# A change to a kernel

A Trainium2 kernel in raw Bass. Each change is traced through the code before it is run; then its result is given, and at the end why.

## The inputs

From the reference program:

~~~python
kernel_name = 'mk_adaln_d1_jaxref_r8_271a69'
~~~

The reference program's inputs, by name, type and shape:

~~~text
L0_attn_y_all: float32 [1, 2048, 128]
L0_attn_Wq: float32 [128, 128]
L0_attn_bq: float32 [128]
L0_attn_Wk: float32 [128, 128]
L0_attn_bk: float32 [128]
L0_attn_Wv: float32 [128, 128]
L0_attn_bv: float32 [128]
L0_attn_Wo: float32 [128, 128]
L0_attn_bo: float32 [128]
L0_ffn_w_router: float32 [128, 16]
L0_ffn_b_router: float32 [16]
L0_ffn_w1: float32 [512, 128]
L0_ffn_b1: float32 [512]
L0_ffn_w2: float32 [128, 512]
L0_ffn_b2: float32 [128]
L0_c: float32 [1, 128]
L0_wmod: float32 [128, 768]
~~~

## The kernel

This version passes the check below. Parts that the changes do not touch are left out, as marked.

~~~python
from contextlib import ExitStack
import concourse.bass as bass
from concourse import mybir
ALU = mybir.AluOpType
ACT = mybir.ActivationFunctionType
AX = mybir.AxisListType
F32 = mybir.dt.float32
F32R = mybir.dt.float32r
BF16 = mybir.dt.bfloat16
P = 128
GT = 4
GW = GT * P
# ... lines 13 to 19 stand in the diff
VECTOR_SPLITS = ()
SCALAR_NORMS = (2, 3, 4, 5, 6, 7)
VECTOR_HALVES = ()
HIDES_FROM = 1
ONE_TURNS = (1, 2, 3)
SWUNG = (0, 1, 2)
UNDER = -87.33
# ... lines 27 to 33 stand in the diff
s26 w23 s27 s28 m0 s29 w24 n5 o2 s30 s31 h1 s32 r1 w25 w26 w27 h2 s33 w28 s34 w29 m1 w30 h3 n6 s35 s36 s37 r2
s38 w31 w32 w33 h4 w34 w35 w36 s39 m2 w37 w38 w39 h5 d0 o3 d1 d2 d3 h6 h7 d4 h8 d5 h9 d6 n7 d7 h10 r3 d8 h11 d9
# ... lines 36 to 54 stand in the diff
def adaln_attention_sparse_ffn(nc, x_in, wq_in, bq_in, wk_in, bk_in, wv_in, bv_in, wo_in, bo_in,
                               wr_in, br_in, w1_in, b1_in, w2_in, b2_in, c_in, wmod_in, out):
    _, T, D = x_in.shape
    HID = w1_in.shape[0]
    NBLK = wr_in.shape[1]
# ... lines 60 to 62 left out
    NG = T // GW
    NH = HID // P
    PADS = 8 - TOPK
    KEYS = NBLK + PADS
    PER = P // NBLK
    QSCALE = float(D) ** -0.5
    assert D == P and wq_in.shape[1] == P and HID == GW and NG == 4
# ... lines 70 to 94 left out
    def run(plan, steps):
        for word in plan.split():
            steps[word[0]](int(word[1:]))
    with ExitStack() as ctx:
        def sb(name, shape, dt=F32):
            return ctx.enter_context(nc.sbuf_tensor(name, shape, dt))
        def sem(name):
            return ctx.enter_context(nc.semaphore(name))
        bank = [ctx.enter_context(nc.psum_tensor(f"bank{i}", [P, GW], F32)) for i in range(8)]
        score_bank = bank[0:3]
        turn_bank = bank[3:5]
        ctx_bank, norm_bank, proj_bank = bank[5], bank[6], bank[7]
# ... lines 107 to 110 left out
        zt_hi, zt_lo = sb("zt_hi", [P, T], F32R), sb("zt_lo", [P, T], F32R)
# ... lines 112 to 114 left out
        p_full = sb("p_full", [P, 2, GW])
        p_hi, p_lo = sb("p_hi", [P, RING, GW], F32R), sb("p_lo", [P, RING, GW], F32R)
        ctx_sb = sb("ctx_sb", [P, GW])
        hid_full = sb("hid_full", [P, 2, GW])
        hid_hi, hid_lo = sb("hid_hi", [P, NH, GW], F32R), sb("hid_lo", [P, NH, GW], F32R)
        y_sb = sb("y_sb", [P, 2, GW])
        res = sb("res", [P, 2, GW])
# ... lines 122 to 129 stand in the diff
        ga_wide, ga_row = sb("ga_wide", [P, P]), sb("ga_row", [P, P])
        gbb2_wide, gbb2_row = sb("gbb2_wide", [P, P]), sb("gbb2_row", [P, P])
        x_due, hid_last = sb("x_due", [P, 2, P]), sb("hid_last", [P, NH, GW // 2])
        back = sb("back", [P, P + 1])
        w1 = sb("w1", [P, NH, P])
        w1_t = sb("w1_t", [P, HID])
        w2, w2_gated = sb("w2", [P, HID]), sb("w2_gated", [P, HID])
        w1t_hi, w1t_lo = sb("w1t_hi", [P, HID], F32R), sb("w1t_lo", [P, HID], F32R)
        w1_full, w2_full = sb("w1_full", [P, HID]), sb("w2_full", [P, HID])
        w2t_hi, w2t_lo = sb("w2t_hi", [P, HID], F32R), sb("w2t_lo", [P, HID], F32R)
        wr = sb("wr", [P, NBLK])
# ... lines 141 to 150 stand in the diff
        gate, half_sign = sb("gate", [P, 6]), sb("half_sign", [P, 2])
        gbb2 = sb("gbb2", [P, 1])
        ident = sb("ident", [P, P])
        ident_b = sb("ident_b", [P, P], BF16)
# ... lines 155 to 161 stand in the diff
        rstd = sb("rstd", [P, 2, NT])
        neg_mean = sb("neg_mean", [P, 2, NT])
        mean_rstd = sb("mean_rstd", [P, 2, NT])
        cmax = sb("cmax", [P, NT, NG])
        nmax = sb("nmax", [P, NG, 2 * P])
        rden = sb("rden", [P, NT])
        shut_by_tensor = (NG - 1,)
        shut, spread = sb("shut", [P, GW], BF16), sb("spread", [P, P], BF16)
# ... lines 170 to 174 left out
        top8 = sb("top8", [P, GT, 8])
        marked = sb("marked", [P, GT, KEYS])
        chosen = sb("chosen", [P, GT, NBLK, PER], BF16)
# ... lines 178 to 185 stand in the diff
        pads_made = sem("pads_made")
# ... lines 187 to 197 stand in the diff
            sem(n) for n in ("w2_turned", "w2_hi_s", "w2_lo_s", "wr_mm", "wr_full_s", "wr_s"))
        stats, power_s = sem("stats"), sem("power_s")
        xn_by_act, xn_by_dve = sem("xn_by_act"), sem("xn_by_dve")
        nmax_s, score_hid = sem("nmax_s"), sem("score_hid")
        dve_step, pool_step = sem("dve_step"), sem("pool_step")
        xt_mm, nt_hi_s, nt_lo_s, z_tok_s = sem("xt_mm"), sem("nt_hi_s"), sem("nt_lo_s"), sem("z_tok_s")
        q_mm, q_hi_s, q_lo_s = sem("q_mm"), sem("q_hi_s"), sem("q_lo_s")
        turn_mm, turn_out, first_max_mm, first_max = (sem(n) for n in ("turn_mm", "turn_out", "first_max_mm", "first_max"))
        scored, p_hi_s, p_full_s, p_bank_s = sem("scored"), sem("p_hi_s"), sem("p_full_s"), sem("p_bank_s")
        p_lo_pool, p_lo_dve, pv_done = sem("p_lo_pool"), sem("p_lo_dve"), sem("pv_done")
        ctx_out = sem("ctx_out")
        logits_mm, keys_s, chosen_s, chosen_turned, keep_s = (
            sem(n) for n in ("logits_mm", "keys_s", "chosen_s", "chosen_turned", "keep_s"))
        hid_hi_s, hid_lo_dve, hid_lo_pool = (sem(n) for n in ("hid_hi_s", "hid_lo_dve", "hid_lo_pool"))
        y_mm, y_out, y_turned, res_s = (sem(n) for n in ("y_mm", "y_out", "y_turned", "res_s"))
        w2_gated_s, gbb2_mm, gbb2_row_s, x_due_s = (sem(n) for n in ("w2_gated_s", "gbb2_mm", "gbb2_row_s", "x_due_s"))
        hid_last_s, row_mm, row_res_s = sem("hid_last_s"), sem("row_mm"), sem("row_res_s")
        x_tiles = x_in.rearrange("b (g i p) d -> g p (b i) d", p=P, i=GT)
        out_tiles = out.rearrange("b (g i p) d -> g p (b i) d", p=P, i=GT)
        row = lambda v: v.rearrange("(o n) -> o n", o=1)
        def grp(a, g):
            return a[:, g * GW:(g + 1) * GW]
        def tile(a, n):
            return a[:, n * P:(n + 1) * P]
# ... lines 222 to 225 left out
        def norm_rows(n):
            return xn1[:, n] if n < NG else xn2[:, n % 2]
        def norm_half(n, first, second):
            return grp(first if n < NG else second, n % NG)
        def norm_applied(n):
            if n == 0:
                return first_applied, GT
            by_act = scalar_applies(n)
            return xn_by_act if by_act else xn_by_dve, sum(scalar_applies(k) == by_act for k in range(1, n + 1))
# ... lines 235 to 264 left out
        value_cols = norm_bank[:, 0:P]
        back_cols, gate_cols = (norm_bank[:, k * P:(k + 1) * P] for k in (0, 1))
        up_bank, down_bank, router_cols = ctx_bank, ctx_bank, ctx_bank[:, 0:NBLK]
        def first_bank(i):
            return (norm_bank, turn_bank[1])[i]
# ... lines 270 to 286 left out
        def _(sp):
            def load(dst, src, done):
                sp.dma_start(dst, src).then_inc(done, 16)
            def load_column(n, src, done):
                load(cols[:, n:n + 1], src.rearrange("(p o) -> p o", o=1), done)
            def load_x(g):
                load(tokens(x, g), x_tiles[g], x_in_s[g])
            def load_bias(n, src, done):
                load(bias_pad[0:1, n, :], row(src), done)
            for i in range(2):
                load(x[:, 2 * i:2 * i + 2, :], x_tiles[0][:, 2 * i:2 * i + 2, :], x_in_s[0] if i else x_first_s)
            load(wk[:], wk_in, wk_in_s)
            sp.wait_ge(pads_made, 1)
            load_bias(BQ, bq_in, bias_qk_in_s)
            load_bias(BK, bk_in, bias_qk_in_s)
            load_x(1)
            load(wmod[:, 2 * D:], wmod_in[:, 2 * D:], mod2_in_s)
            load(w1[:], w1_in.rearrange("(p m) d -> p m d", p=P), w1_in_s)
            load(wv[:], wv_in, wv_in_s)
# ... lines 306 to 313 stand in the diff
            load(wr[:], wr_in, wr_in_s)
            load(br_row[:], row(br_in), wr_in_s)
            for n in range(NG):
# ... lines 317 to 324 left out
        def _(pool):
# ... lines 326 to 329 left out
            def step(ins):
                ahead(ins)
                pool.wait_ge(pool_step, steps[0])
# ... lines 333 to 349 left out
            def token_halves(g):
                pool.wait_ge(*norm_applied(g))
# ... lines 352 to 354 left out
            def gates():
# ... lines 356 to 360 left out
                pool.tensor_scalar(ga_wide[:], ident[:], 0.0, gate[:, GA:GA + 1], ALU.mult, ALU.add).then_inc(gate_s, 1)
                pool.wait_ge(b2_in_s, 16)
                step(pool.tensor_scalar(gbb2[:], gate[:, GB:GB + 1], cols[:, B2:B2 + 1], None, ALU.mult))
                pool.tensor_scalar(gbb2_wide[:], ident[:], 0.0, gbb2[:], ALU.mult, ALU.add).then_inc(gate_s, 1)
            def prepare(i):
                if i == 0:
                    pool.memset(pow_half[:], -0.5)
                    step(pool.memset(ident[:], 0.0))
                    pool.affine_select(out=ident[:], in_=ident[:], compare_op=ALU.not_equal, fill=1.0, base=0,
                                       pattern=[[-1, P]], channel_multiplier=1).then_inc(ident_made, 1)
                elif i == 6:
                    pool.wait_ge(mod_out, 1)
                    gates()
                elif i == 1:
# ... lines 375 to 383 stand in the diff
                    step(pool.memset(unseen[:], 0.0))
                    pool.affine_select(out=unseen[:], in_=unseen[:], compare_op=ALU.is_ge, fill=FAR, base=0,
                                       pattern=[[1, P]], channel_multiplier=-1).then_inc(unseen_made, 1)
# ... lines 387 to 389 left out
                elif i == 11:
                    pool.wait_ge(wr_full_s, 1)
                    pool.wait_ge(wr_in_s, 32)
                    step(pool.tensor_tensor(wr_full[0:1, :], wr_full[0:1, :], br_row[:], ALU.add))
                    step(pool.tensor_copy(wr_halves[:, 0, :], wr_full[:]))
# ... lines 395 to 399 left out
                elif i == 12:
                    pool.wait_ge(gbb2_row_s, 1)
                    pool.wait_ge(*emptied(f"o{NG - 1}", 1))
# ... lines 403 to 408 stand in the diff
                    step(pool.affine_select(out=spread_full[:], in_=spread_full[:], compare_op=ALU.is_ge, fill=0.0, base=0,
                                            pattern=[[1, P]], channel_multiplier=-PER))
                    step(pool.affine_select(out=spread_full[:], in_=spread_full[:], compare_op=ALU.is_ge, fill=0.0,
                                            base=PER - 1, pattern=[[-1, P]], channel_multiplier=PER))
# ... lines 413 to 423 left out
            run(GPSIMD_PLAN, {"z": prepare, "j": first_half_power, "p": power, "u": token_halves, "l": split, "k": hidden_low})
        @block.scalar
        def _(act):
            act.dma_start(cols[:, C:C + 1], c_in.rearrange("o p -> p o")).then_inc(c_in_s, 16)
            act.dma_start(wmod[:, 0:2 * D], wmod_in[:, 0:2 * D]).then_inc(mod1_in_s, 16)
            act.dma_start(wq[:], wq_in).then_inc(wq_in_s, 16)
            act.wait_ge(warm_made, 1)
            nc.scalar.activation(warm[:, 1:2], warm[:, 0:1], ACT.Exp)
# ... lines 432 to 449 stand in the diff
                elif i == 6:
                    act.wait_ge(w1_turned, 1)
                    nc.scalar.copy(w1_t[:], up_bank[:]).then_inc(w1_t_s, 1)
                elif i == 11:
                    act.wait_ge(mod_out, 1)
                    act.wait_ge(base_made, 1)
                    nc.scalar.activation(lift2[:, 1:], base[:, 1:], ACT.Identity, scale=one_cb[:])
                    nc.scalar.copy(lift2[:, 0:1], mod[:, SB_:SB_ + 1]).then_inc(lift_s, 1)
                elif i == 12:
                    act.wait_ge(wr_mm, 1)
                    nc.scalar.copy(wr_full[:], router_cols).then_inc(wr_full_s, 1)
                elif i == 9:
                    act.wait_ge(w1_mm, 1)
                    nc.scalar.copy(w1_full[:], up_bank[:]).then_inc(w1_full_s, 1)
                elif i == 7:
                    act.wait_ge(w1_bias_s, 1)
                    nc.scalar.copy(w1t_hi[:], w1_full[:]).then_inc(w1_hi_s, 1)
                elif i == 13:
                    act.wait_ge(w2_in_s, 16)
                    act.wait_ge(gate_s, 1)
                    nc.scalar.activation(w2_gated[:], w2[:], ACT.Identity, scale=gate[:, GB:GB + 1]).then_inc(w2_gated_s, 1)
                elif i == 14:
                    act.wait_ge(gbb2_mm, 1)
                    nc.scalar.copy(gbb2_row[:], proj_bank[:, 0:P]).then_inc(gbb2_row_s, 1)
                elif i == 15:
                    store_row(act, 0)
                elif i == 8:
                    act.wait_ge(w2_turned, 1)
                    nc.scalar.copy(w2_full[:], down_bank[:])
                    nc.scalar.copy(w2t_hi[:], down_bank[:]).then_inc(w2_hi_s, 1)
            def apply(n):
                k = n // NG
                act.wait_ge(power_s, n + 1)
                if n == 0 or n == NG:
                    act.wait_ge(ones_made, n // NG + 1)
                elif n >= NG + 2:
                    act.wait_ge(xt_mm, n - 1)
                for i in range(GT):
                    t = n % NG * GT + i
                    last = nc.scalar.activation(norm_rows(n)[:, i, 1:], x[:, t, 1:], ACT.Identity,
                                                bias=mean_rstd[:, k, t:t + 1], scale=rstd[:, k, t:t + 1])
                last.then_inc(xn_by_act, 1)
            def first_high(i):
                half = slice(i * GW // 2, (i + 1) * GW // 2)
                act.wait_ge(xt_mm if i else first_turned, 1)
                nc.scalar.copy(zt_hi[:, half], first_bank(i)[:, 0:GW // 2]).then_inc(nt_hi_s if i else first_hi, 1)
            def norm_high(n):
                act.wait_ge(xt_mm, n + 1)
                nc.scalar.copy(norm_half(n, zt_hi, h_hi), norm_bank[:]).then_inc(nt_hi_s, 1)
            def q_high(g):
                act.wait_ge(q_mm, g + 1)
                nc.scalar.copy(grp(g_hi, g), proj_bank[:]).then_inc(q_hi_s, 1)
            def exps(t):
# ... lines 503 to 510 left out
                if whole(t):
                    nc.scalar.activation(p_last[:], src, ACT.Exp).then_inc(p_hi_s, 1)
                    return
                nc.scalar.activation(p_hi[:, s, w:], src, ACT.Exp).then_inc(p_hi_s, 1)
                if vector_splits(t):
                    nc.scalar.activation(src, src, ACT.Exp).then_inc(p_bank_s, 1)
                else:
# ... lines 518 to 520 left out
                    nc.scalar.activation(p_full[:, n % 2, w:], src, ACT.Exp).then_inc(p_full_s, 1)
            def ctx_copy(g):
# ... lines 523 to 525 left out
                nc.scalar.copy(ctx_sb[:], ctx_bank[:]).then_inc(ctx_out, 1)
            def keep_copy(g):
                act.wait_ge(chosen_turned, g + 1)
                if g in shut_by_tensor:
                    nc.scalar.copy(shut[:], norm_bank[:, 0:GW // 2].bitcast(BF16)).then_inc(keep_s, 1)
                else:
# ... lines 532 to 535 left out
                    nc.scalar.copy(keeps, chose).then_inc(keep_s, 1)
            def hidden(n):
# ... lines 538 to 541 left out
                if by_tensor:
                    half = GW // 2
                    nc.scalar.activation(hid_hi[:, n % NH, 0:half], turned_bank(f"h{n}")[:, 0:half], ACT.Relu).then_inc(hid_hi_s, 1)
                    nc.scalar.activation(hid_last[:, n % NH, :], turned_bank(f"h{n}")[:, half:], ACT.Relu).then_inc(hid_last_s, 1)
                    return
                nc.scalar.copy(hid_hi[:, n % NH, :], hid_full[:, n % 2, :]).then_inc(hid_hi_s, 1)
            def y_copy(n):
                g, part = n, result_part(n)
                act.wait_ge(y_mm, NH * (n + 1))
                if n == 0:
                    act.wait_ge(gate_s, 2)
                elif n >= 2:
                    act.wait_ge(y_turned, g - 1)
                nc.scalar.activation(y_sb[:, g % 2, part], y_bank(n)[:, part], ACT.Identity, bias=gbb2[:]).then_inc(y_out, 1)
# ... lines 556 to 558 left out
        def _(dve):
            steps = [0]
            def step(ins):
                steps[0] += 1
                ins.then_inc(dve_step, 1)
                dve.wait_ge(dve_step, steps[0])
# ... lines 565 to 585 left out
            def first_apply(i):
                dve.wait_ge(power_s if i else first_power, 1)
                if i == 0:
                    dve.wait_ge(ones_made, 1)
                for t in (2 * i, 2 * i + 1):
                    nc.vector.tensor_scalar(norm_rows(0)[:, t, 1:], x[:, t, 1:], mv[:, 0, t, 0:1],
                                            rstd[:, 0, t:t + 1], ALU.subtract, ALU.mult).then_inc(first_applied, 1)
# ... lines 593 to 599 left out
            def first_low(i):
                half = slice(i * GW // 2, (i + 1) * GW // 2)
                dve.wait_ge(nt_hi_s if i else first_hi, 1)
                last = nc.vector.tensor_tensor(zt_lo[:, half], first_bank(i)[:, 0:GW // 2], zt_hi[:, half].bitcast(F32),
                                               ALU.subtract)
                if i:
                    last.then_inc(nt_lo_s, 1)
            def norm_low(n):
                dve.wait_ge(nt_hi_s, n + 1)
                nc.vector.tensor_tensor(norm_half(n, zt_lo, h_lo), norm_bank[:],
                                        norm_half(n, zt_hi, h_hi).bitcast(F32), ALU.subtract).then_inc(nt_lo_s, 1)
            def q_low(g):
                dve.wait_ge(q_hi_s, g + 1)
                nc.vector.tensor_tensor(grp(g_lo, g), proj_bank[:], grp(g_hi, g).bitcast(F32),
                                        ALU.subtract).then_inc(q_lo_s, 1)
            def row_max(k):
# ... lines 616 to 618 left out
                if g == 0:
                    dve.wait_ge(first_max_mm, r + 1)
                    if r == 0:
                        dve.wait_ge(ones_made, 2)
# ... lines 623 to 638 left out
            def shift(g):
                dve.wait_ge(*filled(f"b{g}"))
                dve.wait_ge(q_lo_s, g + 1)
# ... lines 642 to 648 left out
            def hide(t):
# ... lines 650 to 654 left out
                nc.vector.tensor_tensor(later, later, unseen[:], ALU.add).then_inc(score_hid, 1)
# ... lines 656 to 660 left out
            def attention_out(g):
                for half in range(2):
                    src = turned_bank(f"o{g}", half)[:].rearrange("p (i d) -> p i d", i=2)
                    t = g * GT + 2 * half
                    dve.wait_ge(*filled(f"o{g}", half))
# ... lines 666 to 706 left out
            def hidden(n):
# ... lines 708 to 713 left out
                nc.vector.scalar_tensor_tensor(out=hid_full[:, n % 2, :], in0=turned_bank(f"h{n}")[:], scalar=0.0,
                                               in1=grp(keep, g), op0=ALU.max, op1=ALU.mult).then_inc(turn_out, 1)
# ... lines 716 to 727 left out
            def finish(n):
                g, part = n, result_part(n)
                if g >= 2:
                    dve.wait_ge(stored[g - 2], 16)
                dve.wait_ge(y_turned, n + 1)
# ... lines 733 to 749 stand in the diff
                                                   in1=fold_hi[:].bitcast(F32), op0=ALU.mult,
                                                   op1=ALU.subtract).then_inc(fold_lo_s, 1)
                elif i == 5:
                    dve.wait_ge(ga_row_s, 1)
                    nc.vector.tensor_tensor(back[:, 0:P], back_cols, ga_row[:], ALU.mult).then_inc(back_s, 1)
                elif i == 6:
                    dve.wait_ge(w1_full_s, 1)
                    dve.wait_ge(b1_in_s, 16)
# ... lines 758 to 766 stand in the diff
                    dve.wait_ge(x_due_s, 1)
                    dve.wait_ge(stored[NG - 3], 16)
                dve.wait_ge(row_mm, i + 1)
                nc.vector.tensor_tensor(res[:, (NG - 1) % 2, t * P:(t + 1) * P], row_bank(i)[:, 0:P], x_due[:, i, :],
                                        ALU.add).then_inc(row_res_s, 1)
            nc.vector.memset(filler[:], 0.0).then_inc(filler_made, 1)
            nc.vector.memset(warm[:, 0:1], 0.0).then_inc(warm_made, 1)
            nc.vector.memset(xn1[:, :, :, 0:1], 1.0).then_inc(ones_made, 1)
            step(nc.vector.memset(back[:, P:P + 1], 0.0))
            nc.vector.memset(back[0:1, P:P + 1], 1.0)
# ... lines 777 to 788 stand in the diff
        def _(pe):
            mm = nc.tensor.matmul
            def three(dst, w_hi, w_lo, m_hi, m_lo, hi_wait=None, lo_wait=None, start=True, stop=True):
                if hi_wait:
                    pe.wait_ge(*hi_wait)
                mm(dst, w_hi, m_hi, start=start, stop=False)
                mm(dst, w_lo, m_hi, start=False, stop=False)
                if lo_wait:
                    pe.wait_ge(*lo_wait)
                return mm(dst, w_hi, m_lo, start=False, stop=stop)
            def turn_free(word, k=0):
                n = turn_of[word] + k
                if n >= 2:
                    pe.wait_ge(turn_out, n - 1)
# ... lines 803 to 814 stand in the diff
                    elif n == 2:
                        pe.wait_ge(back_s, 1)
                elif n == NG:
                    pe.wait_ge(nt_lo_s, NG)
                    pe.wait_ge(ones_made, 2)
# ... lines 820 to 837 stand in the diff
                g, r, c = chunk_of[k]
                w = chunk_width(g, r, c)
                if g > 0:
                    dst = turned_bank(f"a{k}")
# ... lines 842 to 849 stand in the diff
                last = mm(dst[:, 0:w], tile(g_hi, g * GT + r), zt_hi[:, c * GW:c * GW + w], start=True, stop=not masked)
                if masked:
                    if k == 0:
                        pe.wait_ge(causal_made, 1)
                        pe.wait_ge(copies_made, 1)
                    last = mm(dst[:, w - P:w], ident_b[:], causal[:], start=False, stop=True)
                last.then_inc(turn_mm if g > 0 else first_max_mm, 1)
            def turn_max(g):
                dst = turned_bank(f"b{g}")
# ... lines 859 to 863 left out
                if one_turn(g):
                    last = nc.tensor.transpose(tile(dst, 0), nmax[:, g, 0:P], ident[:])
                else:
                    for r in range(GT):
                        last = nc.tensor.transpose(tile(dst, r), nmax[:, g, Q * r:Q * r + P], ident[:])
                last.then_inc(turn_mm, 1)
            def first_passes(t):
                g, j = tile_of[t]
                w = from_col[t]
                dst = score_bank[t % SCORE_BANKS]
                if t >= SCORE_BANKS:
# ... lines 875 to 882 stand in the diff
                if j == 0:
                    pe.wait_ge(q_hi_s, g + 1)
                    pe.wait_ge(nt_lo_s, g + 1)
                high = g_hi[:, g * GW + w:(g + 1) * GW]
                mm(dst[:, w:], tile(zt_hi, j), high, start=True, stop=False)
                mm(dst[:, w:], tile(zt_lo, j), high, start=False, stop=False)
            def score(t):
                g, j = tile_of[t]
                w = from_col[t]
                dst = score_bank[t % SCORE_BANKS]
                if t not in SCORED_AHEAD:
                    first_passes(t)
                if j == 0:
                    pe.wait_ge(q_lo_s, g + 1)
# ... lines 897 to 902 left out
            def weigh(t):
# ... lines 904 to 913 left out
                if whole(t):
                    pe.wait_ge(p_hi_s, t + 1)
                    mm(ctx_bank[:, w:], norm_rows(g)[:, GT - 1, :], p_last[:], start=False, stop=True).then_inc(pv_done, 1)
                    return
                three(ctx_bank[:, w:], z_hi[:, j, :], z_lo[:, j, :], p_hi[:, s, w:], p_lo[:, s, w:],
                      (p_hi_s, t + 1), split_done(t), start=(j == 0), stop=(j == GT * (g + 1) - 1)).then_inc(pv_done, 1)
# ... lines 920 to 926 stand in the diff
                    turn_free(f"o{g}", half)
                    for i in range(2):
                        last = mm(dst[:, 2 * i * P:2 * i * P + P + 1], tile(ctx_sb, 2 * half + i), back[:],
                                  start=True, stop=True)
                    last.then_inc(turn_mm, 1)
            def router(g):
                halves = wr_halves[:].rearrange("p s e -> p (s e)")
                if g in SWUNG:
                    pe.wait_ge(nt_hi_s, NG + g + 1)
                    pe.wait_ge(nt_lo_s, NG + g + 1)
# ... lines 937 to 939 left out
                    mm(norm_bank[0:Q, :], halves, grp(h_lo, g), start=False, stop=True).then_inc(logits_mm, 1)
                    return
                sums = [sums_bank(g)[:, i * 2 * NBLK:(i + 1) * 2 * NBLK] for i in range(GT)]
                if g == NG - 1:
                    pe.wait_ge(*score_free(TILES - 1))
                    pe.wait_ge(nt_hi_s, NG + g + 1)
                else:
                    pe.wait_ge(nt_lo_s, NG + g + 1)
                for i in range(GT):
                    mm(sums[i], tile(h_hi, g * GT + i), halves, start=(i == 0), stop=False)
                pe.wait_ge(nt_lo_s, NG + g + 1)
# ... lines 951 to 966 left out
            def hidden(n):
                g, m = n // NH, n % NH
                dst = turned_bank(f"h{n}")
# ... lines 970 to 977 left out
                if m == 0:
                    pe.wait_ge(nt_lo_s, NG + g + 1)
# ... lines 980 to 982 left out
            def shut_channels(n):
                pe.wait_ge(keep_s, n // NH + 1)
                mm(turned_bank(f"h{n}")[:], spread[:], shut[:], start=False, stop=True).then_inc(turn_mm, 1)
# ... lines 986 to 991 left out
            def down(n):
                k, m = n // NH, n % NH
                g, part = k, result_part(k)
                if m == 0:
                    if k == 0:
                        pe.wait_ge(w2_lo_s, 1)
                        pe.wait_ge(q_lo_s, NG)
# ... lines 999 to 1006 left out
            def turn_y(n):
# ... lines 1008 to 1015 left out
                for i in range(part.start // P, part.stop // P):
                    last = nc.tensor.transpose(tile(result_bank(n), i), tile(y_sb[:, g % 2], i), ident[:])
                last.then_inc(y_turned, 1)
            def prepare(i):
# ... lines 1020 to 1030 stand in the diff
                    pe.wait_ge(wk_in_s, 16)
                    mm(score_bank[2][:, 0:P], wk[:], lift1[:], start=False, stop=True).then_inc(wqk_mm, 1)
                elif i == 10:
                    pe.wait_ge(ident_made, 1)
                    pe.wait_ge(bias_qk_in_s, 32)
                    mm(score_bank[1][:, 0:P], bias_pad[:, BQ, :], ident[:], start=True, stop=False)
                    mm(score_bank[2][:, 0:P], bias_pad[:, BK, :], ident[:], start=True, stop=False)
                elif i == 2:
                    pe.wait_ge(wqk_t_s, 2)
# ... lines 1040 to 1063 stand in the diff
                    for m in range(NH):
                        last = nc.tensor.transpose(tile(up_bank, m), w1[:, m, :], ident[:])
# ... lines 1066 to 1072 stand in the diff
                    pe.wait_ge(wr_full_s, 1)
                    for m in range(NH):
                        last = nc.tensor.transpose(tile(down_bank, m), dealt(w2_gated[:])[:, m], ident[:])
                    last.then_inc(w2_turned, 1)
# ... lines 1077 to 1094 stand in the diff
        'L0_attn_Wo', 'L0_attn_bo', 'L0_ffn_w_router', 'L0_ffn_b_router', 'L0_ffn_w1', 'L0_ffn_b1', 'L0_ffn_w2',
        'L0_ffn_b2', 'L0_c', 'L0_wmod']
_OUTS = [((1, 2048, 128), 'float32')]
# ... lines 1098 to 1115 left out
~~~

## The check

Each version is built for the chip and then run in the instruction-level simulator with its race detector on. The run must end, and the outputs must be finite and agree with the reference within bounds. A version can fail by a data race, a semaphore race, a deadlock, NaN or inf, wrong values, a read of memory that it has not written, or a refusal by the build. The simulator fills memory that was never written with NaN and refuses most reads of bytes that still belong to an earlier tile. The race detector takes semaphore waits and drains, with what follows from them, as order. Queue order serves between TensorE's matmuls and transposes, except in the row-tile case below; on another engine it does not order a compute instruction's write after an earlier compute instruction's read, whatever the distance. It also counts as data races, when nothing orders them, two engines on one PSUM bank and 32-partition quadrant, reads included; two matmuls from different row tiles of one tiling mode into one bank and quadrant; and two Pool instructions in which different Q7 cores both read or both write the same 16 partitions, the cores being counted from each operand's start partition. A wait on an engine's compute instruction covers its earlier compute instructions. Most reads of SBUF or PSUM bytes last written under another tensor's name are refused, padding included.

## Change 1, to the kernel above

~~~diff
--- before.py
+++ after.py
@@ -13,7 +13,7 @@
 EPS = 1e-5
 FAR = -1e30
 FURTHEST = 3e38
-WAKE = 8
+WAKE = 32
 Q = 32
 RING = 6
 SCORE_BANKS = 3
@@ -27,7 +27,7 @@
 SCORED_AHEAD = (0, 1, 2, 4, 5, 6)
 FIRST_MAXES = ("a0", "a1", "a2", "a3")
 TENSOR_PLAN = """
-i1 i0 i3 z0 i2 z10 z1 n0 z2 z6 z3 q0 z4 z7 a0 a1 a2 a3 n1 p2 p1 p0 b0 q1 s0 s1 a4 a5 z5 s2 a6 s3 a7 n2 w0 a8 a9
+z0 z10 f0 z1 f1 z2 z6 q0 z3 z4 z7 a0 a1 a2 a3 n1 p2 p1 p0 b0 q1 s0 s1 a4 a5 z5 s2 a6 s3 a7 n2 w0 a8 a9
 w1 w2 w3 a10 a11 p4 z9 p6 z8 b1 q2 o0 n3 s4 a12 p5 a13 s5 s6 a14 s7 a15 a16 w4 s8 a17 w5 a18 s9 a19 q3 a20 s10
 a21 w6 a22 s11 a23 w7 a24 w8 b2 w9 a25 w10 s12 a26 s13 a27 s14 w11 s15 a28 a29 w12 s16 o1 s17 s18 s19 a30 a31
 s20 w13 s21 a32 w14 a33 s22 a34 w15 a35 s23 w16 a36 a37 w17 w18 a38 a39 n4 w19 w20 b3 w21 r0 w22 s24 s25 h0 z11
@@ -36,19 +36,19 @@
 d10 m3 y0 h12 v12 h13 v13 y1 d11 h14 v14 h15 v15 d12 d13 y2 d14 d15 t0 y3 t1
 """
 SCALAR_PLAN = """
-z0 z1 j0 j1 z3 z6 z11 q0 z4 n1 z9 a2 q1 e0 z5 e1 e2 n2 e3 c0 z13 z12 a3 z8 q2 e4 n3 e5 e6 e7 e8 q3 e9 e10 e11
+z0 z2 j0 z1 j1 z3 q0 z6 z11 z4 n1 z9 a2 q1 e0 z5 e1 e2 n2 e3 c0 z13 z12 a3 z8 q2 e4 n3 e5 e6 e7 e8 q3 e9 e10 e11
 e12 e13 c1 e14 e15 e16 z7 e17 e18 e19 e20 a4 e21 n4 e22 e23 a5 e24 e25 e26 c2 m0 e27 e28 e29 n5 e30 h0 e31 e32
 a6 h1 e33 m1 e34 n6 e35 e36 e37 z14 h2 h3 e38 e39 c3 h4 m2 h5 y0 h6 h7 a7 h8 n7 h9 y1 h10 m3 h11 h12 h13 y2 h14
 h15 y3 z15
 """
 VECTOR_PLAN = """
-j0 z0 j1 a0 z1 a1 g1 z3 u0 u1 z10 g2 v1 s0 s1 s2 s3 q0 n1 b0 g3 s4 s5 z5 s6 s7 q1 s8 s9 s10 s11 n2 b1 x0 s12 s13
+j0 j1 z1 a0 z2 a1 u0 z3 u1 g1 z10 g2 v1 s0 s1 s2 s3 q0 n1 b0 g3 s4 s5 z5 s6 s7 q1 s8 s9 s10 s11 n2 b1 x0 s12 s13
 s14 q2 s15 s16 n3 s17 i8 s18 s19 i9 s20 s21 i10 s22 s23 s24 i11 b2 s25 z6 s26 s27 q3 s28 s29 g4 x1 g5 s30 i20
 s31 s32 s33 s34 s35 i21 s36 s37 i22 s38 s39 n4 i23 b3 m0 c0 h0 x2 n5 g6 h1 m1 c1 n6 i36 h2 h3 i37 m2 i38 c2 i39
 h4 h5 x3 g7 h6 h7 h8 h9 n7 h10 m3 c3 h11 f0 k12 k13 f1 k14 k15 f2 f3 t0 t1
 """
 GPSIMD_PLAN = """
-z0 z1 z4 j0 j1 u0 p1 z7 p2 z6 z8 l0 l1 l2 p3 u1 z11 u2 l4 l5 l6 l7 l8 l9 z10 l10 l12 l13 l14 l15 l16 l17 l18 p4
+z0 z1 j0 j1 z4 u0 p1 z7 p2 z6 z8 l0 l1 l2 z13 p3 u1 z11 u2 l4 l5 l6 l7 l8 l9 z10 l10 l12 l13 l14 l15 l16 l17 l18 p4
 l19 l20 l21 p5 l22 z9 u3 l24 l25 l26 l27 l28 l29 l30 p6 l31 k0 l32 l33 k1 l34 l35 l36 k2 l37 l38 k3 k4 k5 p7 k6
 k7 k8 k9 k10 k11 z12
 """
@@ -122,8 +122,9 @@
         future, unseen = sb("future", [P, GW]), sb("unseen", [P, P])
         wq, wk, wv, wo = (sb(n, [P, P]) for n in ("wq", "wk", "wv", "wo"))
         wq_t, wk_t, wv_t = (sb(n, [P, P]) for n in ("wq_t", "wk_t", "wv_t"))
-        bias_pad = sb("bias_pad", [P, 4, P])
+        bias_pad = sb("bias_pad", [P, 2, P])
         b1_row, br_row = sb("b1_row", [1, HID]), sb("br_row", [1, NBLK])
+        bo_row, bo_gated = sb("bo_row", [1, P]), sb("bo_gated", [1, P])
         base = sb("base", [P, P])
         lift1, lift2 = sb("lift1", [P, P]), sb("lift2", [P, P])
         fold_hi, fold_lo = sb("fold_hi", [P, P], F32R), sb("fold_lo", [P, P], F32R)
@@ -141,10 +142,10 @@
         wr_full = sb("wr_full", [P, NBLK])
         wr_halves = sb("wr_halves", [P, 2, NBLK], F32R)
         wmod = sb("wmod", [P, 6 * D])
-        cols = sb("cols", [P, 2])
-        C, B2 = range(2)
-        BQ, BK, BV, BO = range(4)
-        silu = sb("silu", [P, 4])
+        cols = sb("cols", [P, 3])
+        C, B2, BV = range(3)
+        BQ, BK = range(2)
+        silu = sb("silu", [P, 3])
         mod, one_cb = sb("mod", [P, 6]), sb("one_cb", [P, 1])
         SA, CA, GA, GB, SB_, CB = range(6)
         MOD_TILE = (0, 1, 2, 5, 3, 4)
@@ -155,7 +156,7 @@
         causal_full, causal = sb("causal_full", [P, P]), sb("causal", [P, P], BF16)
         pow_half = sb("pow_half", [P, GT])
         warm = sb("warm", [P, 2])
-        filler = sb("filler", [P, GW], BF16)
+        filler = sb("filler", [P, P], BF16)
         keep = sb("keep", [P, T], BF16)
         st = sb("st", [P, 2, NT, 6])
         mv = sb("mv", [P, 2, NT, 2])
@@ -178,8 +179,8 @@
         x_in_s = [sem(f"x_loaded{g}") for g in range(NG)]
         c_in_s, mod1_in_s, mod2_in_s, wq_in_s, wk_in_s, wv_in_s, wo_in_s = (
             sem(n) for n in ("c_loaded", "wmod1_loaded", "wmod2_loaded", "wq_loaded", "wk_loaded", "wv_loaded", "wo_loaded"))
-        bias_qk_in_s, bias_vo_in_s, w1_in_s, b1_in_s, w2_in_s, wr_in_s, b2_in_s = (
-            sem(n) for n in ("bias_qk_loaded", "bias_vo_loaded", "w1_loaded", "b1_loaded", "w2_loaded", "router_loaded", "b2_loaded"))
+        bias_qk_in_s, bv_in_s, bo_in_s, w1_in_s, b1_in_s, w2_in_s, wr_in_s, b2_in_s = (
+            sem(n) for n in ("bias_qk_loaded", "bv_loaded", "bo_loaded", "w1_loaded", "b1_loaded", "w2_loaded", "router_loaded", "b2_loaded"))
         x_first_s, first_applied = sem("x_first_loaded"), sem("first_applied")
         first_stats, first_power, first_turned, first_hi = (
             sem(n) for n in ("first_stats", "first_power", "first_turned", "first_hi"))
@@ -187,11 +188,12 @@
         stored = [sem(f"stored{g}") for g in range(NG)]
         ident_made, copies_made, causal_made, future_made, unseen_made, warm_made, filler_made, base_made, ones_made, keys_made, spread_made = (
             sem(n) for n in ("ident_made", "copies_made", "causal_made", "future_made", "unseen_made", "warm_made", "filler_made", "base_made", "ones_made", "keys_made", "spread_made"))
-        exp_c_s, silu_s, mod_mm, mod_out, lift_s, gate_s = (
-            sem(n) for n in ("exp_c_s", "silu_s", "mod_mm", "mod_out", "lift_s", "gate_s"))
+        tanh_c_s, silu_s, mod_mm, mod_out, lift_s, gate_s = (
+            sem(n) for n in ("tanh_c_s", "silu_s", "mod_mm", "mod_out", "lift_s", "gate_s"))
         wqk_mm, wqk_t_s, fold_mm, fold_hi_s, fold_lo_s = (
             sem(n) for n in ("wqk_mm", "wqk_t_s", "fold_mm", "fold_hi_s", "fold_lo_s"))
-        wv_mm, wv_t_s, back_mm, ga_row_s, back_s = (sem(n) for n in ("wv_mm", "wv_t_s", "back_mm", "ga_row_s", "back_s"))
+        wv_mm, wv_t_s, back_mm, ga_row_s, back_s, back_bias_s = (
+            sem(n) for n in ("wv_mm", "wv_t_s", "back_mm", "ga_row_s", "back_s", "back_bias_s"))
         w1_turned, w1_t_s, w1_mm, w1_full_s, w1_bias_s, w1_hi_s, w1_lo_s = (
             sem(n) for n in ("w1_turned", "w1_t_s", "w1_mm", "w1_full_s", "w1_bias_s", "w1_hi_s", "w1_lo_s"))
         w2_turned, w2_hi_s, w2_lo_s, wr_mm, wr_full_s, wr_s = (
@@ -306,8 +308,8 @@
             load_x(2)
             load(w2[:], w2_in, w2_in_s)
             load(wo[:], wo_in, wo_in_s)
-            load_bias(BV, bv_in, bias_vo_in_s)
-            load_bias(BO, bo_in, bias_vo_in_s)
+            load_column(BV, bv_in, bv_in_s)
+            load(bo_row[:], row(bo_in), bo_in_s)
             load_column(B2, b2_in, b2_in_s)
             load_x(3)
             load(b1_row[:], row(b1_in), b1_in_s)
@@ -375,9 +377,10 @@
                     step(pool.memset(causal_full[:], 0.0))
                     step(pool.affine_select(out=causal_full[:], in_=causal_full[:], compare_op=ALU.is_ge, fill=FAR, base=0,
                                             pattern=[[-1, P]], channel_multiplier=1))
+                    pool.tensor_copy(ident_b[:], ident[:]).then_inc(copies_made, 1)
                     pool.tensor_copy(causal[:], causal_full[:]).then_inc(causal_made, 1)
                 elif i == 7:
-                    step(pool.memset(future[:, GW - P:], 0.0))
+                    step(pool.memset(future[:], 0.0))
                     pool.affine_select(out=future[:, GW - P:], in_=future[:, GW - P:], compare_op=ALU.is_ge, fill=FAR, base=0,
                                        pattern=[[-1, P]], channel_multiplier=1).then_inc(future_made, 1)
                 elif i == 8:
@@ -403,6 +406,12 @@
                     for i in range(2):
                         last = pool.tensor_tensor(x_due[:, i, :], x[:, NT - 2 + i, :], gbb2_row[:], ALU.add)
                     last.then_inc(x_due_s, 1)
+                elif i == 13:
+                    pool.wait_ge(ga_row_s, 1)
+                    pool.wait_ge(bo_in_s, 16)
+                    step(pool.tensor_tensor(bo_gated[:], bo_row[:], ga_row[0:1, :], ALU.mult))
+                    pool.wait_ge(back_s, 1)
+                    pool.tensor_tensor(back[0:1, 0:P], back[0:1, 0:P], bo_gated[:], ALU.add).then_inc(back_bias_s, 1)
                 elif i == 4:
                     ahead(pool.memset(unchosen[:, :, NBLK:], 0.0))
                     step(pool.memset(spread_full[:], FAR))
@@ -432,18 +441,25 @@
             def prepare(i):
                 if i == 0:
                     act.wait_ge(c_in_s, 16)
-                    nc.scalar.activation(silu[:, 0:1], cols[:, C:C + 1], ACT.Exp, scale=-1.0).then_inc(exp_c_s, 1)
+                    nc.scalar.activation(silu[:, 0:1], cols[:, C:C + 1], ACT.Identity, scale=0.5)
+                    nc.scalar.activation(silu[:, 1:2], cols[:, C:C + 1], ACT.Tanh, scale=0.5).then_inc(tanh_c_s, 1)
+                    act.wait_ge(tanh_c_s, 1)
+                    nc.scalar.activation(silu[:, 2:3], silu[:, 1:2], ACT.Identity, scale=silu[:, 0:1],
+                                         bias=silu[:, 0:1]).then_inc(silu_s, 1)
+                elif i == 2:
+                    act.wait_ge(mod_mm, 2)
+                    nc.scalar.copy(lift1[:, 0:1], score_bank[0][:, SA:SA + 1]).then_inc(lift_s, 1)
                 elif i == 1:
                     act.wait_ge(wqk_mm, 1)
                     nc.scalar.copy(wq_t[:], score_bank[1][:, 0:P]).then_inc(wqk_t_s, 1)
-                    act.wait_ge(wqk_mm, 2)
-                    nc.scalar.copy(wk_t[:], score_bank[2][:, 0:P]).then_inc(wqk_t_s, 1)
                 elif i == 3:
                     act.wait_ge(fold_mm, 1)
                     nc.scalar.activation(fold_hi[:], score_bank[0][:, 0:P], ACT.Identity, scale=QSCALE).then_inc(fold_hi_s, 1)
                 elif i == 4:
                     act.wait_ge(wv_mm, 1)
-                    nc.scalar.copy(wv_t[:], value_cols).then_inc(wv_t_s, 1)
+                    act.wait_ge(bv_in_s, 16)
+                    nc.scalar.copy(wv_t[:, 1:], value_cols[:, 1:])
+                    nc.scalar.activation(wv_t[:, 0:1], value_cols[:, 0:1], ACT.Identity, bias=cols[:, BV:BV + 1]).then_inc(wv_t_s, 1)
                 elif i == 5:
                     act.wait_ge(back_mm, 1)
                     nc.scalar.copy(ga_row[:], gate_cols).then_inc(ga_row_s, 1)
@@ -733,17 +749,14 @@
                 nc.vector.tensor_tensor(res[:, g % 2, part], result_bank(n)[:, part],
                                         tokens(x, g).rearrange("p i d -> p (i d)")[:, part], ALU.add).then_inc(res_s, 1)
             def prepare(i):
-                if i == 0:
-                    dve.wait_ge(exp_c_s, 1)
-                    step(nc.vector.tensor_scalar(silu[:, 1:2], silu[:, 0:1], 1.0, None, ALU.add))
-                    step(nc.vector.reciprocal(silu[:, 2:3], silu[:, 1:2]))
-                    nc.vector.tensor_tensor(silu[:, 3:4], cols[:, C:C + 1], silu[:, 2:3], ALU.mult).then_inc(silu_s, 1)
-                elif i == 1:
+                if i == 1:
                     dve.wait_ge(mod_mm, 1)
                     dve.wait_ge(base_made, 1)
                     nc.vector.scalar_tensor_tensor(out=lift1[:, 1:], in0=base[:, 1:], scalar=score_bank[0][:, CA:CA + 1],
-                                                   in1=base[:, 1:], op0=ALU.mult, op1=ALU.add)
-                    nc.vector.tensor_copy(lift1[:, 0:1], score_bank[0][:, SA:SA + 1]).then_inc(lift_s, 1)
+                                                   in1=base[:, 1:], op0=ALU.mult, op1=ALU.add).then_inc(lift_s, 1)
+                elif i == 2:
+                    dve.wait_ge(wqk_mm, 2)
+                    nc.vector.tensor_copy(wk_t[:], score_bank[2][:, 0:P]).then_inc(wqk_t_s, 1)
                 elif i == 3:
                     dve.wait_ge(fold_hi_s, 1)
                     nc.vector.scalar_tensor_tensor(out=fold_lo[:], in0=score_bank[0][:, 0:P], scalar=QSCALE,
@@ -758,9 +771,9 @@
                     bias = w1_full[0:1, :].rearrange("p (m q) -> p m q", m=NH)
                     nc.vector.tensor_tensor(bias, bias, dealt(b1_row[:]), ALU.add).then_inc(w1_bias_s, 1)
                 elif i == 10:
-                    dve.wait_ge(mod_mm, 2)
-                    nc.vector.tensor_copy(mod[:, 2:6], score_bank[1][:, 2:6])
-                    nc.vector.tensor_scalar(one_cb[:], score_bank[1][:, CB:CB + 1], 1.0, None, ALU.add).then_inc(mod_out, 1)
+                    dve.wait_ge(mod_mm, 3)
+                    nc.vector.tensor_copy(mod[:, 2:6], score_bank[0][:, P + 2:P + 6])
+                    nc.vector.tensor_scalar(one_cb[:], score_bank[0][:, P + CB:P + CB + 1], 1.0, None, ALU.add).then_inc(mod_out, 1)
             def row_finish(i):
                 t = GT // 2 + i
                 if i == 0:
@@ -777,12 +790,11 @@
             nc.vector.memset(xn2[:, :, :, 0:1], 1.0)
             nc.vector.memset(bias_pad[:], 0.0).then_inc(pads_made, 1)
             nc.vector.memset(keys[:], FURTHEST).then_inc(keys_made, 1)
-            nc.vector.memset(future[:, 0:GW - P], 0.0)
-            nc.vector.memset(nmax[:], 0.0).then_inc(ones_made, 1)
             dve.wait_ge(ident_made, 1)
             step(nc.vector.tensor_copy(base[:], ident[:]))
             nc.vector.memset(base[0:1, 1:], -1.0).then_inc(base_made, 1)
-            nc.vector.tensor_copy(ident_b[:], ident[:]).then_inc(copies_made, 1)
+            nc.vector.memset(nmax[:, 0, :], 0.0)
+            nc.vector.memset(nmax[:, 1:, 0:P], 0.0).then_inc(ones_made, 1)
             run(VECTOR_PLAN, {"z": prepare, "j": first_stat, "a": first_apply, "v": apply, "u": first_low, "g": norm_stats, "n": norm_low, "q": q_low, "s": row_max, "b": shift,
                               "i": hide, "l": split, "x": attention_out, "m": logits, "c": choose, "h": hidden, "k": hidden_low, "f": finish, "t": row_finish})
         @block.tensor
@@ -803,12 +815,8 @@
                 else:
                     pe.wait_ge(first_max, 3 + n)
             def turn_norm(n):
-                if n > 0:
-                    pe.wait_ge(*norm_applied(n))
-                else:
-                    pe.wait_ge(ident_made, 1)
-                    pe.wait_ge(ones_made, 1)
-                if 0 < n < NG:
+                pe.wait_ge(*norm_applied(n))
+                if n < NG:
                     pe.wait_ge(nt_lo_s, n)
                     if n == 1:
                         pe.wait_ge(wv_t_s, 1)
@@ -820,18 +828,27 @@
                 elif n > NG:
                     pe.wait_ge(keep_s, n - NG)
                 for i in range(GT):
-                    if n == 0:
-                        pe.wait_ge(first_applied, i + 1)
-                    dst = tile(norm_bank, i) if n > 0 else tile(first_bank(i // 2), i % 2)
-                    last = nc.tensor.transpose(dst, norm_rows(n)[:, i, :], ident[:])
-                    if n == 0 and i == 1:
-                        last.then_inc(first_turned, 1)
+                    last = nc.tensor.transpose(tile(norm_bank, i), norm_rows(n)[:, i, :], ident[:])
                 last.then_inc(xt_mm, 1)
+            def turn_first(half):
+                if half == 0:
+                    pe.wait_ge(ident_made, 1)
+                    pe.wait_ge(ones_made, 1)
+                for i in range(2):
+                    pe.wait_ge(first_applied, 2 * half + i + 1)
+                    last = nc.tensor.transpose(tile(first_bank(half), i), norm_rows(0)[:, 2 * half + i, :], ident[:])
+                last.then_inc(xt_mm if half else first_turned, 1)
             def project_q(g):
                 if g == 0:
+                    pe.wait_ge(fold_hi_s, 1)
+                    pe.wait_ge(nt_hi_s, 1)
+                    mm(proj_bank[:], fold_hi[:], grp(zt_hi, 0), start=True, stop=False)
                     pe.wait_ge(fold_lo_s, 1)
-                else:
-                    pe.wait_ge(q_lo_s, g)
+                    mm(proj_bank[:], fold_lo[:], grp(zt_hi, 0), start=False, stop=False)
+                    pe.wait_ge(nt_lo_s, 1)
+                    mm(proj_bank[:], fold_hi[:], grp(zt_lo, 0), start=False, stop=True).then_inc(q_mm, 1)
+                    return
+                pe.wait_ge(q_lo_s, g)
                 three(proj_bank[:], fold_hi[:], fold_lo[:], grp(zt_hi, g), grp(zt_lo, g),
                       (nt_hi_s, g + 1), (nt_lo_s, g + 1)).then_inc(q_mm, 1)
             def find_max(k):
@@ -842,8 +859,6 @@
                     turn_free(f"a{k}")
                 else:
                     dst = first_max_bank(r)
-                    if r == 1:
-                        pe.wait_ge(mod_out, 1)
                 if r == 0:
                     pe.wait_ge(q_hi_s, g + 1)
                 masked = c == g and masked_by_tensor(g)
@@ -875,8 +890,8 @@
                     pe.wait_ge(*score_free(t - SCORE_BANKS))
                 elif t == 0:
                     pe.wait_ge(fold_lo_s, 1)
+                    pe.wait_ge(mod_out, 1)
                 elif t == 1:
-                    pe.wait_ge(mod_out, 1)
                     pe.wait_ge(first_max, 2)
                 else:
                     pe.wait_ge(first_max, 1)
@@ -920,7 +935,7 @@
             def project_out(g):
                 pe.wait_ge(ctx_out, g + 1)
                 if g == 0:
-                    pe.wait_ge(back_s, 1)
+                    pe.wait_ge(back_bias_s, 1)
                     pe.wait_ge(ones_made, 2)
                 for half in range(2):
                     dst = turned_bank(f"o{g}", half)
@@ -1020,11 +1035,10 @@
                 if i == 0:
                     pe.wait_ge(silu_s, 1)
                     pe.wait_ge(mod1_in_s, 16)
-                    for n in range(2):
-                        last = mm(score_bank[0][:, n:n + 1], tile(wmod, n), silu[:, 3:4], start=True, stop=True)
-                    last.then_inc(mod_mm, 1)
+                    for n in (CA, SA):
+                        mm(score_bank[0][:, n:n + 1], tile(wmod, n), silu[:, 2:3], start=True, stop=True).then_inc(mod_mm, 1)
                 elif i == 1:
-                    pe.wait_ge(lift_s, 1)
+                    pe.wait_ge(lift_s, 2)
                     pe.wait_ge(ones_made, 1)
                     pe.wait_ge(wq_in_s, 16)
                     mm(score_bank[1][:, 0:P], wq[:], lift1[:], start=False, stop=True).then_inc(wqk_mm, 1)
@@ -1040,24 +1054,20 @@
                     mm(score_bank[0][:, 0:P], wq_t[:], wk_t[:], start=True, stop=True).then_inc(fold_mm, 1)
                 elif i == 3:
                     pe.wait_ge(mod2_in_s, 16)
-                    pe.wait_ge(wqk_t_s, 1)
                     for n in range(2, 6):
-                        last = mm(score_bank[1][:, n:n + 1], tile(wmod, MOD_TILE[n]), silu[:, 3:4], start=True, stop=True)
+                        last = mm(score_bank[0][:, P + n:P + n + 1], tile(wmod, MOD_TILE[n]), silu[:, 2:3], start=True, stop=True)
                     last.then_inc(mod_mm, 1)
                 elif i == 4:
                     pe.wait_ge(wv_in_s, 16)
-                    pe.wait_ge(bias_vo_in_s, 32)
                     pe.wait_ge(nt_lo_s, 1)
-                    mm(value_cols, wv[:], lift1[:], start=True, stop=False)
-                    mm(value_cols, bias_pad[:, BV, :], ident[:], start=False, stop=True).then_inc(wv_mm, 1)
+                    mm(value_cols, wv[:], lift1[:], start=True, stop=True).then_inc(wv_mm, 1)
                 elif i == 5:
                     pe.wait_ge(wo_in_s, 16)
                     pe.wait_ge(wv_t_s, 1)
                     pe.wait_ge(gate_s, 1)
                     pe.wait_ge(nt_lo_s, 2)
-                    mm(back_cols, wv_t[:], wo[:], start=True, stop=False)
-                    mm(back_cols, ident[:], bias_pad[:, BO, :], start=False, stop=True)
-                    mm(gate_cols, ga_wide[:], ident[:], start=True, stop=True).then_inc(back_mm, 1)
+                    mm(back_cols, wv_t[:], wo[:], start=True, stop=True)
+                    nc.tensor.transpose(gate_cols, ga_wide[:], ident[:]).then_inc(back_mm, 1)
                 elif i == 6:
                     pe.wait_ge(w1_in_s, 16)
                     pe.wait_ge(ident_made, 1)
@@ -1066,7 +1076,7 @@
                     last.then_inc(w1_turned, 1)
                 elif i == 7:
                     pe.wait_ge(w1_t_s, 1)
-                    pe.wait_ge(lift_s, 2)
+                    pe.wait_ge(lift_s, 3)
                     mm(up_bank[:], lift2[:], w1_t[:], start=True, stop=True).then_inc(w1_mm, 1)
                 elif i == 8:
                     pe.wait_ge(w2_gated_s, 1)
@@ -1077,18 +1087,19 @@
                 elif i == 11:
                     pe.wait_ge(gate_s, 2)
                     pe.wait_ge(q_lo_s, NG)
-                    mm(proj_bank[:, 0:P], gbb2_wide[:], ident[:], start=True, stop=True).then_inc(gbb2_mm, 1)
+                    nc.tensor.transpose(proj_bank[:, 0:P], gbb2_wide[:], ident[:]).then_inc(gbb2_mm, 1)
                 elif i == 9:
                     pe.wait_ge(wr_in_s, 32)
-                    pe.wait_ge(lift_s, 2)
+                    pe.wait_ge(lift_s, 3)
                     pe.wait_ge(ctx_out, 1)
                     mm(router_cols, lift2[:], wr[:], start=True, stop=True).then_inc(wr_mm, 1)
             def wake(i):
-                mm(ctx_bank[:, 0:GW // 2], filler[:, 0:P], filler[:, 0:GW // 2], start=True, stop=True)
+                for _ in range(2):
+                    mm(ctx_bank[:, 0:P], filler[:], filler[:], start=True, stop=True)
             pe.wait_ge(filler_made, 1)
             for _ in range(WAKE):
-                mm(ctx_bank[:], filler[:, 0:P], filler[:], start=True, stop=True)
-            run(TENSOR_PLAN, {"i": wake, "z": prepare, "n": turn_norm, "q": project_q, "a": find_max, "b": turn_max,
+                mm(ctx_bank[:, 0:P], filler[:], filler[:], start=True, stop=True)
+            run(TENSOR_PLAN, {"i": wake, "z": prepare, "f": turn_first, "n": turn_norm, "q": project_q, "a": find_max, "b": turn_max,
                               "p": first_passes, "s": score, "w": weigh, "o": project_out, "r": router, "m": turn_choice, "h": hidden,
                               "v": shut_channels, "d": down, "t": down_rows, "y": turn_y})
 _INS = ['L0_attn_y_all', 'L0_attn_Wq', 'L0_attn_bq', 'L0_attn_Wk', 'L0_attn_bk', 'L0_attn_Wv', 'L0_attn_bv',
~~~

### Trace

1. Inventory, in diff order.
- WAKE becomes 32. The tensor plan opens `z0 z10 f0 z1 f1 z2 z6 q0 z3`; the scalar plan opens `z0 z2 j0 z1 j1 z3`; the vector plan opens `j0 j1 z1 a0 z2 a1 u0 z3 u1`; GpSimd moves j0 and j1 up and gains z13.
- `bias_pad` shrinks to two rows; `bo_row` and `bo_gated` are new; `cols` grows to 3, `silu` shrinks to 3, `filler` becomes [P, P].
- Semaphores: `bv_in_s`, `bo_in_s`, `tanh_c_s`, `back_bias_s`.
- SP loads bv as a column and bo as a row.
- GpSimd makes `ident_b`, clears all of `future`, and adds the gated bo to `back`.
- ScalarE computes silu by Tanh, copies `lift1[:, 0:1]`, and adds bv into `wv_t`.
- VectorE keeps `lift1[:, 1:]` and takes `wk_t`; `mod` is read from score_bank[0] at P + 2 to P + 5; the `nmax` memsets narrow.
- TensorE: `turn_first`, a split `project_q`, moved waits, `n in (CA, SA)` with an increment each, z3 into bank 0, transposes, `lift_s` counts 2 and 3, shorter fillers.

2. Is silu right? `silu[:, 0:1]` is c/2 and `silu[:, 1:2]` is tanh(c/2). `act.wait_ge(tanh_c_s, 1)` covers both earlier writes on the same engine. The third is tanh(c/2)·c/2 + c/2, which equals c·sigmoid(c). TensorE reads column 2 after `silu_s`. The values agree.

3. First use of score_bank[0], TensorE z0. With `SA, CA = 0, 1` the loop runs n = 1, then n = 0. Each is `mm(score_bank[0][:, n:n + 1], ..., start=True, stop=True).then_inc(mod_mm, 1)`. So `mod_mm` reaches 1 when the CA column is complete, and 2 when the SA column is complete. The second `start=True` clears bits only, so the CA data stays.

4. Who reads after `mod_mm` 1? VectorE z1: `dve.wait_ge(mod_mm, 1)`, `dve.wait_ge(base_made, 1)`, then `scalar_tensor_tensor(... scalar=score_bank[0][:, CA:CA + 1] ...)`. That reads bank 0 on all 128 partitions. Does anything place it after the SA matmul, or the SA matmul after it? The SA matmul has no wait between it and the CA matmul. `base_made` comes from VectorE itself. j0 and j1 precede z1 in the vector plan; their bodies are left out, but they are statistics over x, and VectorE's printed wait on TensorE here is only the count of 1. Before the change both matmuls preceded the single increment, so the read was ordered after both.

The columns differ (byte 4 against byte 0), but bank and quadrants are the same. The Trainium skill's PSUM page says two engines on one bank and quadrant collide even at disjoint columns, and that guarding goes by bank and quadrant. TensorE writing SA and VectorE reading CA are therefore an unordered pair.

5. Second pair: ScalarE z2 does `act.wait_ge(mod_mm, 2)` and `nc.scalar.copy(lift1[:, 0:1], score_bank[0][:, SA:SA + 1])`. VectorE z1 does not wait on ScalarE, and ScalarE z2 does not wait on z1. Both increment `lift_s`, and only TensorE waits for 2. Two readers of bank 0 on different engines are unordered, and reads against reads count. The earlier code had both reads on VectorE. Their writes into `lift1` are disjoint columns of SBUF, so those do not conflict.

6. Is the later use of bank 0 ordered? TensorE z1 waits `lift_s` 2, so both readers are done. z2 waits `wqk_t_s` 2 and writes the fold. ScalarE z3 reads it, then VectorE z3 after `fold_hi_s`. `project_q(0)` waits `fold_lo_s`, so TensorE z3 writes columns P + 2 to P + 5 after both fold reads. VectorE z10 reads after `mod_mm` 3, and `first_passes(0)` waits `mod_out`. The later uses are ordered.

7. Semaphore counts. `lift_s` gets one from VectorE z1, one from ScalarE z2, and the third from ScalarE z11 behind `mod_out`, which VectorE gives after z1. So 2 cannot be met by the third. `wqk_t_s` gets one from each engine and the printed waits ask for 2. `mod_mm` comes from TensorE alone.

8. Deadlock at the opening? TensorE f0 needs a0, which follows VectorE z1, which needs z0's first matmul. TensorE z1 needs both lifts. VectorE z2 waits `wqk_mm` 2, then a1 runs, which frees f1. ScalarE j0 needs f0 and z1 needs `wqk_mm` 1. ScalarE j1 needs `xt_mm` from f1. TensorE z2 needs both copies. VectorE z3 needs the fold, u1 needs j1, and q0 needs u1. Each link points backwards, so no cycle appears.

9. The bv term: `wv_t[:, 0:1]` gets `cols[:, BV]` as bias, which is what the padded row times ident gave in column 0. The bo term: row 0 of `back` becomes (v + 0)·ga plus bo·ga, equal to (v + bo)·ga. GpSimd waits `ga_row_s`, `bo_in_s` and `back_s`; TensorE waits `back_bias_s`. All operands there are SBUF, legal for GpSimd.

10. Unwritten memory: `future` is cleared whole before `future_made`. For `nmax`, group 0 is read to Q·3 + P = 224 of 256 columns, all cleared. Groups 1 to 3 are in `ONE_TURNS`, so only 0:P is read, which is cleared. `filler` is wholly written. `ident_b` is written before `copies_made`, which TensorE awaits. None is read unwritten in the printed lines.

11. Weighing: values, counts and build rules hold in the printed lines. The bank 0 pair in step 4 is met at the very start and no printed wait orders it, with step 5 as a second instance. The forecast is a data race on score_bank[0] between TensorE's SA matmul and VectorE's read of CA.

Verdict before the run: it fails with a data race (chance of passing: 10 in 100).

### Result

The version failed with a data race.

~~~text
PsumBankConflict: PSUM bank conflict (core 0): DVE READ(bank0) and the earlier PE WRITE(bank0) both use PSUM bank 0, partitions 0-31, and nothing orders them: the earlier instruction is PE instruction #34 and engine DVE is only synchronized with PE instructions through #33.
Prior Instruction I-1239 :  PE Matmult out=[dt.float32@bank0_set:[[512, 128], [1, 1]]] in=[dt.float32@silu_set+2:[[3, 128], [1, 1]], dt.float32@wmod_set:[[768, 128], [1, 128]]] start_tensor_calc=True stop_tensor_calc=True tile_size=(128, 128) tile_position=(0, 0)  update:S[mod_mm]++1
Current Instruction I-719 : DVE TensorScalarPtr wait:S[base_made]>=1 out=[dt.float32@lift1_set+1:[[128, 128], [1, 127]]] in=[dt.float32@base_set+1:[[128, 128], [1, 127]], dt.float32@bank0_set+1:[[512, 128], [1, 1]], dt.float32@base_set+1:[[128, 128], [1, 127]]] op0=AluOpType.mult reverse0=False op1=AluOpType.add reverse1=False apply_transpose=False is_tensor_scalar_addr=False is_scalar_tensor_tensor=True is_tensor_tensor_scan=False negate_second_output=False  update:S[lift_s]++1
~~~

## Trying a fix

Step 4 found this: PE instruction #34 is the SA matmul, writing column 0 of bank 0, while DVE's `mod_mm` 1 covers only #33, CA. Step 5's ScalarE read shares the cause. SA needs its own idle bank: `proj_bank` keeps the split and cures both pairs.

~~~diff
--- before.py
+++ after.py
@@ -449,5 +449,5 @@
                 elif i == 2:
                     act.wait_ge(mod_mm, 2)
-                    nc.scalar.copy(lift1[:, 0:1], score_bank[0][:, SA:SA + 1]).then_inc(lift_s, 1)
+                    nc.scalar.copy(lift1[:, 0:1], proj_bank[:, SA:SA + 1]).then_inc(lift_s, 1)
                 elif i == 1:
                     act.wait_ge(wqk_mm, 1)
@@ -1036,6 +1036,6 @@
                     pe.wait_ge(silu_s, 1)
                     pe.wait_ge(mod1_in_s, 16)
-                    for n in (CA, SA):
-                        mm(score_bank[0][:, n:n + 1], tile(wmod, n), silu[:, 2:3], start=True, stop=True).then_inc(mod_mm, 1)
+                    for n, dst in ((CA, score_bank[0]), (SA, proj_bank)):
+                        mm(dst[:, n:n + 1], tile(wmod, n), silu[:, 2:3], start=True, stop=True).then_inc(mod_mm, 1)
                 elif i == 1:
                     pe.wait_ge(lift_s, 2)
~~~

VectorE now reads bank 0 after its only early matmul, and ScalarE reads bank 7 after SA. TensorE waits for `lift_s` 2 in z1, before q0 overwrites `proj_bank`, so reuse is ordered. Counts and SBUF space stay as they were. No printed opening step before q0 uses that bank. The remaining risk is a second fault hidden behind this one, in the left-out bank choices or the moved waits. Chance of passing: 84 in 100.

The patched version passed the check.

The pass confirms that the bank 0 race is gone and that the left-out bank choices and moved waits hid no second fault that the check finds; the patched version was not run on a chip. The patch cures the fault without a new wait. It keeps the split increment and the reads divided between ScalarE and VectorE, and uses `proj_bank`, which is idle before q0 in the printed lines. The write of SA and its read have to move together.

## Why change 1 failed

The deciding rule stands in the Trainium skill's PSUM page: two engines on one bank and quadrant need order, whatever the columns. Before the change one increment followed both matmuls, and both reads were on VectorE. A chip is exposed as well: the page records `PSUM_COLLISION` and wrong read data when such accesses overlap. Whether these two short accesses overlap in time is not run.

The trace in hindsight. Step 4 decided it, with exactly the pair in the message. Step 5's second pair was also unordered by the printed lines; the repair puts its two reads in different banks, but no run reported the pair. Step 4 left the bodies of j0 and j1 unseen; the message settles that they bring no order with the SA matmul. The failing result does not test the closures on deadlock, values and unwritten memory in steps 2 and 6 to 10. The patched version differs from the failing one only in where SA is written and read, so its pass bears those closures out for the rest of the change, within what the check covers.

To carry over. When one increment after several matmuls is split so that a reader can start early, check that every later matmul covered by the old count that writes the PSUM bank and a quadrant being read is still ordered against the read; disjoint columns do not help. When reads of one bank and quadrant are divided between VectorE and ScalarE, check that they are ordered too.
